# A change to a kernel

A Trainium2 kernel in raw Bass. Each change is traced through the code before it is run; then its result is given, and at the end why.

## The inputs

From the reference program:

~~~python
kernel_name = 'mk_sandwich_d1_jaxref_r4_087db0'
_drawn_inputs = setup_inputs
def setup_inputs(seed: int=0):
    np.random.seed(seed)
    _w = jnp.asarray
    def _L0_attn_setup():
        import jax, jax.numpy as jnp
        import numpy as np
        N_EMBED = 512
        N_HEAD = 16
        HEAD_DIM = N_EMBED // N_HEAD
        def _rotate(x):
            x1, x2 = jnp.split(x, 2, axis=-1)
            return jnp.concatenate((-x2, x1), axis=-1)
        key = jax.random.key(seed)
        k1, k2, k3 = jax.random.split(key, 3)
        B, T = (2, 512)
        x = jax.random.normal(k1, (B, T, N_EMBED), dtype=jnp.float32)
        w_attn = jax.random.normal(k2, ((N_HEAD + 2) * HEAD_DIM, N_EMBED), dtype=jnp.float32) * 0.02
        w_out = jax.random.normal(k3, (N_EMBED, N_EMBED), dtype=jnp.float32) * 0.02
        return {'x': x, 'w_attn': w_attn, 'w_out': w_out}
    _L0_attn_in = _L0_attn_setup()
    def _L0_ffn_setup():
        import jax, jax.numpy as jnp
        import numpy as np
        key = jax.random.key(seed)
        k1, k2, k3, k4 = jax.random.split(key, 4)
        B, S, D_IN, D_OUT = (4, 1024, 512, 512)
        x = jax.random.normal(k1, (B, S, D_IN), dtype=jnp.float32)
        weight = jax.random.normal(k2, (D_OUT, D_IN), dtype=jnp.float32) * 0.02
        scale_weight = jax.random.uniform(k3, (D_OUT,), dtype=jnp.float32, minval=0.5, maxval=1.5)
        bias = jax.random.normal(k4, (D_OUT,), dtype=jnp.float32) * 0.02
        return {'x': x, 'weight': weight, 'scale_weight': scale_weight, 'bias': bias}
    _L0_ffn_in = _L0_ffn_setup()
    _d = {'L0_attn_x': _L0_attn_in['x'], 'L0_attn_w_attn': _L0_attn_in['w_attn'], 'L0_attn_w_out': _L0_attn_in['w_out'], 'L0_ffn_weight': _L0_ffn_in['weight'], 'L0_ffn_scale_weight': _L0_ffn_in['scale_weight'], 'L0_ffn_bias': _L0_ffn_in['bias']}
    _x0 = _d['L0_attn_x']
    _d['L0_attn_x'] = jax.random.normal(jax.random.fold_in(jax.random.key(seed), 1), (1, 2048, 512), dtype=_x0.dtype)
    del _x0
    return _d
def setup_inputs(seed=0):
    import zlib
    import numpy as np
    out = dict(_drawn_inputs(seed))
    spreads = {}
    factors = {}
    for name, (base, spread) in spreads.items():
        noise = np.random.default_rng([zlib.crc32(name.encode()), seed]).standard_normal(out[name].shape)
        drawn = base * np.exp(spread * noise) if base else spread * noise
        out[name] = jnp.asarray(drawn.astype(out[name].dtype))
    for name, factor in factors.items():
        out[name] = (out[name] * factor).astype(out[name].dtype)
    return out
~~~

## The kernel

This version passes the check below. Parts that the changes do not touch are left out, as marked.

~~~python
from contextlib import ExitStack
import concourse.bass as bass
from concourse import mybir
F32 = mybir.dt.float32
F32R = mybir.dt.float32r
ALU = mybir.AluOpType
ACT = mybir.ActivationFunctionType
AX = mybir.AxisListType
P = 128
T = 2048
E = 512
D = 32
H = E // D
QKV = E + 2 * D
KE = E // P
TILES = T // P
QB = 512
NQB = T // QB
UT = QB // P
HG = P // D
NG = NQB * H // HG
KC = T // P
KB = T // QB
QROWS = 3 * D
MROW = QROWS
AROWS = QROWS + 2
SCALE = float(D) ** -0.5
EPS = 1e-5
PV_LAG = 4
PRING = 8
MAXUNITS = HG * UT * KB
MAX_PLAN = [0, 2, 6, 6, 3, 3, 6, 6, 6, 6, 6, 6, 6, 2, 0, 0]
assert sum(MAX_PLAN) == MAXUNITS and len(MAX_PLAN) == KC
TAKE_STEP = PV_LAG
FILLS = 3 * HG
def build(nc, x, w_qkv_t, w_out_t, w_ffn_t, ffn_scale, ffn_bias, cos, sin, eye, out):
    x_t = x.rearrange("b (t p) e -> p (b t) e", p=P)
    out_t = out.rearrange("b (t p) e -> p (b t) e", p=P)
    with ExitStack() as ctx:
        def sb(name, shape, dt=F32):
            return ctx.enter_context(nc.sbuf_tensor(name, shape, dt))
        def psum(name, shape):
            return ctx.enter_context(nc.psum_tensor(name, shape, F32))
        def sem(name):
            return ctx.enter_context(nc.semaphore(name))
        wout = sb("wout", [P, KE, E])
        wffn = sb("wffn", [P, KE, E])
        bias_b = sb("bias_b", [P, E])
# ... lines 49 to 57 left out
        k_op = sb("k_op", [AROWS, T], F32R)
        q_op = sb("q_op", [AROWS, 2, HG, QB], F32R)
        v_sb = sb("v_sb", [P, KC, D])
        probs = sb("probs", [P, PRING, HG * QB])
        pair_sum = sb("pair_sum", [P, 2, HG * QB])
        wqkv = pair_sum[:].rearrange("p b n -> p (b n)")[:, 0:KE * QKV].rearrange("p (k n) -> p k n", k=KE)
        max_part = sb("max_part", [P, HG * UT, KB])
        neg_max = sb("neg_max", [P, HG * UT])
        nm_hi = sb("nm_hi", [HG * UT, P], F32R)
        nm_lo = sb("nm_lo", [HG * UT, P], F32R)
        o_sb = sb("o_sb", [P, QB])
        den_sb = sb("den_sb", [P, QB])
        rden = sb("rden", [P, QB])
        def room(slot, n, size=E):
            return probs[:, slot, 0:n * size].rearrange("p (n e) -> p n e", n=n)
        x_in = [room(0, 4), room(1, 4)]
        xln = room(2, 4)
        xT = room(3, 2)
        q_rot = probs[:, 3, 2 * E:4 * E].rearrange("p (n e) -> p n e", n=2)
        rot_a = room(4, 1, E + D)[:, 0, :]
# ... lines 78 to 81 left out
        yn = probs[:, 2, 0:2 * E].rearrange("p (n e) -> p n e", n=2)
        xl2 = probs[:, 2, 2 * E:4 * E].rearrange("p (n e) -> p n e", n=2)
        x2T = probs[:, 3, 0:2 * E].rearrange("p (n e) -> p n e", n=2)
        zb = probs[:, 3, 2 * E:4 * E].rearrange("p (n e) -> p n e", n=2)
        att_t = room(4, 4)
        zn = probs[:, 5, 0:2 * E].rearrange("p (n e) -> p n e", n=2)
        o_t = probs[:, 5, 2 * E:4 * E].rearrange("p (n e) -> p n e", n=2)
        st_a = sb("st_a", [P, 4, 6])
        mv_a = sb("mv_a", [P, 4, 2])
        sd_a = sb("sd_a", [P, 4])
        rs_a = sb("rs_a", [P, 4])
        st_e = sb("st_e", [P, 3, 6])
        mv_e = sb("mv_e", [P, 3, 2, 2])
        sd_e = sb("sd_e", [P, 3, 2])
        rs_e = sb("rs_e", [P, 3, 2])
        nm_e = sb("nm_e", [P, 2])
        s_ps = psum("s_ps", [P, 2, 2 * QB])
        mx_ps = psum("mx_ps", [P, 2, QB])
        o_ps = psum("o_ps", [P, QB])
        den_ps = psum("den_ps", [P, QB])
        w_loaded = sem("w_loaded")
        t_loaded = sem("t_loaded")
        e_loaded = sem("e_loaded")
        x_loaded = [sem("x_loaded0"), sem("x_loaded1")]
# ... lines 106 to 108 left out
        stats_a = sem("stats_a")
        std_a = sem("std_a")
        normed = sem("normed")
        x_turned = sem("x_turned")
        xT_ready = sem("xT_ready")
        qkv_done = sem("qkv_done")
        v_taken = sem("v_taken")
# ... lines 116 to 120 left out
        mx_done = sem("mx_done")
        mx_reduced = sem("mx_reduced")
# ... lines 123 to 126 left out
        qk_done = sem("qk_done")
        exp_done = sem("exp_done")
# ... lines 129 to 132 left out
        den_taken = sem("den_taken")
# ... lines 134 to 138 left out
        y_stat = sem("y_stat")
# ... lines 140 to 148 left out
        x2_turned = sem("x2_turned")
        x2T_ready = sem("x2T_ready")
        z_done = sem("z_done")
        z_biased = sem("z_biased")
# ... lines 153 to 157 left out
        stored = [sem("stored0"), sem("stored1")]
        def wait(eng, s, n):
            if not isinstance(n, int) or n > 0:
                eng.wait_ge(s, n)
        def span(eng, first, last, end, body):
            for i in range(first):
                body(i)
            with eng.Fori(first, end - last) as i:
                body(i)
            for i in range(end - last, end):
                body(i)
        PAIRS = NG // 2
        SLOT_CHUNKS = NQB + 1
        def has(tile):
            return not isinstance(tile, int) or 0 <= tile < TILES
        block = ctx.enter_context(nc.Block())
        @block.sync
        def _(sp):
# ... lines 176 to 190 left out
            def fill(g, b):
                for h in range(HG):
                    rows = slice(h * D, (h + 1) * D)
                    for at, part in enumerate((q_hi, q_hi, q_lo)):
                        sp.dma_start(q_op[at * D:(at + 1) * D, b, h, :].bitcast(F32),
                                     part[rows, bass.ds(g, 1), :]).then_inc(q_filled[b], 16)
            def fill_max(g, b):
                wait(sp, neg_split, 2 * (g + 1))
                for at, part in enumerate((nm_hi, nm_lo)):
                    sp.dma_start(q_op[MROW + at:MROW + at + 1, b, :, :].rearrange("r h (u q) -> r (h u) q", u=UT)
                                 .bitcast(F32), part[:].bitcast(F32)).then_inc(m_filled, 16)
# ... lines 202 to 205 left out
            def turn(j):
                for b in range(2):
                    g = 2 * j + b
                    if isinstance(g, int) and g + 1 == NG:
                        break
                    wait(sp, qk_done, 2 * KC * g)
                    fill(g + 1, 1 - b)
                    fill_max(g + 1, 1 - b)
            span(sp, 1, 1, PAIRS, turn)
            sp.wait_ge(att_ready, NG)
            sp.wait_ge(pv_done, NG * KC)
            sp.wait_ge(pairs_summed, NG * KC // 2)
            def slots(j):
                for u in range(4):
# ... lines 220 to 233 left out
        def _(pool):
            nc.gpsimd.memset(ones[:], 1.0).then_inc(const_set, 1)
            nc.gpsimd.memset(eps[:], EPS).then_inc(const_set, 1)
            pool.wait_ge(const_set, 2)
            nc.gpsimd.memset(k_op[MROW:MROW + 2, :].bitcast(F32), 1.0).then_inc(const_set, 1)
            pool.wait_ge(e_loaded, 64)
            pool.wait_ge(const_set, 3)
            for k in range(KE):
                nc.gpsimd.tensor_tensor(wffn[:, k, :], wffn[:, k, :], scale_b[:], ALU.mult).then_inc(scaled, 1)
            def turn(j):
                for i in range(KC):
                    n = j * KC + i
                    wait(pool, exp_done, 4 * n + 4)
                    wait(pool, den_done, n - 1)
                    c = 2 * i % PRING
                    nc.gpsimd.tensor_tensor(pair_sum[:, i % 2, :], probs[:, c, :], probs[:, c + 1, :],
                                            ALU.add).then_inc(pairs_summed, 1)
            span(pool, 1, 1, PAIRS, turn)
            def slots(j):
                for u in range(4):
                    s = 4 * j + u
                    if has(s - 1):
                        t, r = s - 1, (u - 1) % 4
                        pool.wait_ge(y_normed, t + 1)
                        pool.wait_ge(xe_loaded[r], 16 * ((j if r < 3 else j - 1) + 1))
                        wait(pool, xl2_ready, t - 3)
                        wait(pool, o_ready, t - 3)
                        nc.gpsimd.tensor_tensor(x1[:, r, :], xe_in[:, r, :], yn[:, (u - 1) % 2, :],
                                                ALU.add).then_inc(x1_ready, 1)
                    if has(s - 4):
                        pool.wait_ge(zn_ready, s - 3)
                        wait(pool, stored[u % 2], 16 * (2 * j - 2 + u // 2))
                        nc.gpsimd.tensor_tensor(o_t[:, u % 2, :], x1[:, u, :], zn[:, u % 2, :],
                                                ALU.add).then_inc(o_ready, 1)
            span(pool, 1, 1, SLOT_CHUNKS, slots)
        @block.scalar
        def _(act):
            act.wait_ge(const_set, 3)
            def chunk(j):
                act.wait_ge(stats_a, j + 1)
                nc.scalar.activation(sd_a[:], mv_a[:, :, 1], ACT.Sqrt, bias=eps[:, 0:1]).then_inc(std_a, 1)
                def take_xT(u):
                    t = 4 * j + u
                    act.wait_ge(x_turned, t + 1)
                    wait(act, qkv_done, t - 1)
                    nc.scalar.activation(xT[:, u % 2, :], mx_ps[:, u % 2, :], ACT.Copy).then_inc(xT_ready, 1)
                def take_v(u):
                    t = 4 * j + u
                    act.wait_ge(qkv_done, t + 1)
                    nc.scalar.activation(v_sb[:, bass.ds(t, 1), :],
                                         s_ps[:, u % 2, E + D:QKV].unsqueeze(1), ACT.Copy).then_inc(v_taken, 1)
                def take_hi(u):
                    t = 4 * j + u
                    act.wait_ge(q_turned, t + 1)
                    nc.scalar.activation(q_hi[:, bass.ds(4 * j, 4), u * P:(u + 1) * P].bitcast(F32R),
                                         o_ps[:].rearrange("p (q n) -> p q n", q=KE), ACT.Copy).then_inc(hi_taken, 1)
                    nc.scalar.activation(k_op[0:QROWS, bass.ds(t * P, P)],
                                         den_ps[0:QROWS, 0:P], ACT.Copy).then_inc(hi_taken, 1)
                take_xT(0)
                take_xT(1)
                take_v(0)
                take_xT(2)
                take_v(1)
                take_hi(0)
                take_xT(3)
                take_v(2)
                take_hi(1)
                take_v(3)
                take_hi(2)
                take_hi(3)
            span(act, 1, 0, NQB, chunk)
            act.wait_ge(lo_taken, 2 * TILES)
            act.wait_ge(q_turned, TILES)
            def turn(j):
                for i in range(2 * KC):
                    b, c = divmod(i, KC)
                    if c == TAKE_STEP and not (isinstance(j, int) and j == 0 and b == 0):
                        act.wait_ge(den_done, (2 * j + b) * KC // 2)
                        wait(act, den_inv, 2 * j + b - 1)
                        nc.scalar.activation(den_sb[:], den_ps[:], ACT.Copy).then_inc(den_taken, 1)
                    n = j * 2 * KC + i
                    for p in range(2):
                        act.wait_ge(qk_done, 2 * n + p + 1)
                        if p == 0:
                            wait(act, pv_done, n - PRING + 1)
                            wait(act, pairs_summed, j * KC + (i // 2 - PRING // 2 + 1))
                        nc.scalar.activation(probs[:, i % PRING, p * 2 * QB:(p + 1) * 2 * QB], s_ps[:, p, :],
                                             ACT.Exp, scale=SCALE).then_inc(exp_done, 1)
            span(act, 1, 1, PAIRS, turn)
            act.wait_ge(den_done, NG * KC // 2)
            act.wait_ge(den_inv, NG - 1)
            nc.scalar.activation(den_sb[:], den_ps[:], ACT.Copy).then_inc(den_taken, 1)
            def std(stat, done, k, t, r):
                act.wait_ge(stat, t + 1)
                nc.scalar.activation(sd_e[:, k, r:r + 1], mv_e[:, k, r, 1:2], ACT.Sqrt,
                                     bias=eps[:, 0:1]).then_inc(done, 1)
            def slots(j):
                for u in range(4):
                    s = 4 * j + u
                    if has(s - 1):
                        std(y_stat, y_std, 0, s - 1, (u - 1) % 2)
                    if has(s - 2):
                        std(x1_stat, x1_std, 1, s - 2, u % 2)
                    if has(s - 3):
                        act.wait_ge(x2_turned, s - 2)
                        wait(act, z_done, s - 4)
                        nc.scalar.activation(x2T[:, (u - 3) % 2, :], mx_ps[:, (u - 3) % 2, :],
                                             ACT.Copy).then_inc(x2T_ready, 1)
                    if has(s - 4):
                        std(z_stat, z_std, 2, s - 4, u % 2)
                    if has(s - 1):
                        act.wait_ge(y_coef, s)
                        wait(act, x1_ready, s - 2)
                        nc.scalar.activation(yn[:, (u - 1) % 2, :], s_ps[:, (u - 1) % 2, 0:E], ACT.Identity,
                                             bias=nm_e[:, (u - 1) % 2:(u - 1) % 2 + 1],
                                             scale=rs_e[:, 0, (u - 1) % 2:(u - 1) % 2 + 1]).then_inc(y_normed, 1)
            span(act, 1, 1, SLOT_CHUNKS, slots)
        @block.vector
        def _(dve):
            dve.wait_ge(t_loaded, 48)
            CHUNK_STEPS = 3 + 1 + 4 * 4
            def chunk_pair(i):
                for b in range(2):
                    j = 2 * i + b
                    own = [CHUNK_STEPS * j]
                    def step(ins):
                        own[0] = own[0] + 1
                        ins.then_inc(dve_step, 1)
                    def settle():
                        dve.wait_ge(dve_step, own[0])
                    dve.wait_ge(x_loaded[b], 16 * (i + 1))
                    for u in range(4):
                        nc.vector.bn_stats(st_a[:, u, :], x_in[b][:, u, :])
                    nc.vector.drain()
                    for u in range(4):
                        ins = nc.vector.bn_aggr(mv_a[:, u, :], st_a[:, u, :])
                        if u < 3:
                            step(ins)
                        else:
                            ins.then_inc(stats_a, 1)
                    dve.wait_ge(std_a, j + 1)
                    step(nc.vector.reciprocal(rs_a[:], sd_a[:]))
                    settle()
                    for u in range(4):
                        wait(dve, x_turned, 4 * j + u - 3)
                        nc.vector.tensor_scalar(xln[:, u, :], x_in[b][:, u, :], mv_a[:, u, 0:1], rs_a[:, u:u + 1],
                                                ALU.subtract, ALU.mult).then_inc(normed, 1)
                    def rotate(u):
                        t = 4 * j + u
                        n = H + 1
                        src = s_ps[:, u % 2, 0:E + D].rearrange("p (h two d) -> p h two d", two=2, d=D // 2)
                        ra = rot_a.rearrange("p (h d) -> p h d", d=D)
                        rb = rot_b.rearrange("p (h two d) -> p h two d", two=2, d=D // 2)
                        cs = cos_sb[:, bass.ds(t, 1), :].to_broadcast([P, n, D])
                        sn = sin_sb[:, bass.ds(t, 1), :]
                        dve.wait_ge(qkv_done, t + 1)
                        dve.wait_ge(v_taken, t + 1)
                        settle()
                        step(nc.vector.tensor_tensor(
                            ra, s_ps[:, u % 2, 0:E + D].rearrange("p (h d) -> p h d", d=D), cs, ALU.mult))
                        for half in range(2):
                            step(nc.vector.tensor_tensor(
                                rb[:, :, half, :], src[:, :, 1 - half, :],
                                sn[:, :, half * D // 2:(half + 1) * D // 2].to_broadcast([P, n, D // 2]), ALU.mult))
                        settle()
                        wait(dve, q_turned, t - 1)
                        step(nc.vector.tensor_tensor(q_rot[:, u % 2, :], rot_a[:, 0:E], rot_b[:, 0:E], ALU.add))
                        nc.vector.tensor_tensor(k3[:, u % 2, :].rearrange("p (n d) -> p n d", n=3),
                                                rot_a[:, E:E + D].unsqueeze(1).to_broadcast([P, 3, D]),
                                                rot_b[:, E:E + D].unsqueeze(1).to_broadcast([P, 3, D]),
                                                ALU.add).then_inc(rotated, 1)
                        settle()
                        dve.wait_ge(rotated, t + 1)
                    def take_lo(u):
                        t = 4 * j + u
                        dve.wait_ge(hi_taken, 2 * t + 2)
                        at = (slice(None), bass.ds(4 * j, 4), slice(u * P, (u + 1) * P))
                        nc.vector.tensor_tensor(q_lo[at].bitcast(F32R), o_ps[:].rearrange("p (q n) -> p q n", q=KE),
                                                q_hi[at], ALU.subtract).then_inc(lo_taken, 1)
                        kl = k_op[D:2 * D, bass.ds(t * P, P)]
                        nc.vector.tensor_tensor(kl, den_ps[D:2 * D, 0:P], kl.bitcast(F32),
                                                ALU.subtract).then_inc(lo_taken, 1)
                    rotate(0)
                    rotate(1)
                    rotate(2)
                    take_lo(0)
                    rotate(3)
                    take_lo(1)
                    take_lo(2)
                    take_lo(3)
            span(dve, 1, 0, NQB // 2, chunk_pair)
            def reduce_units(g, first, count):
                for k in range(first, first + count):
                    n = g * MAXUNITS + k
                    dve.wait_ge(mx_done, n + 1)
                    nc.vector.tensor_reduce(max_part[:, k // KB, k % KB:k % KB + 1], mx_ps[:, k % 2, :], AX.X,
                                            ALU.max).then_inc(mx_reduced, 1)
            def negate(g):
                dve.wait_ge(mx_reduced, (g + 1) * MAXUNITS)
                wait(dve, neg_turned, g)
                nc.vector.tensor_reduce(neg_max[:], max_part[:], AX.X, ALU.max, negate=True).then_inc(neg_ready, 1)
            def split(g):
                dve.wait_ge(neg_turned, g + 1)
# ... lines 437 to 457 left out
            def turn(j):
                for b in range(2):
                    g = 2 * j + b
                    more = not (isinstance(g, int) and g + 1 == NG)
                    before = not (isinstance(g, int) and g == 0)
                    first = 0
                    for c in range(KC):
                        if c == TAKE_STEP and before:
                            take(g - 1)
                        if more:
                            reduce_units(g + 1, first, MAX_PLAN[c])
                            first += MAX_PLAN[c]
                            if MAX_PLAN[c] and first == MAXUNITS:
                                negate(g + 1)
                                split(g + 1)
                        if c == TAKE_STEP and before:
                            invert(g - 1)
                        if c == TAKE_STEP + 1 and before:
                            finish(g - 1)
# ... lines 477 to 480 left out
            def stats(src, k, r, stat, t):
                nc.vector.bn_stats(st_e[:, k, :], src)
                nc.vector.drain()
                nc.vector.bn_aggr(mv_e[:, k, r, :], st_e[:, k, :]).then_inc(stat, 1)
# ... lines 485 to 487 left out
            def slots(j):
                for u in range(4):
                    s = 4 * j + u
                    if has(s - 1):
                        t, r = s - 1, (u - 1) % 2
                        dve.wait_ge(y_done, t + 1)
                        wait(dve, y_normed, t - 1)
                        stats(s_ps[:, r, 0:E], 0, r, y_stat, t)
                    if has(s - 2):
                        t, r = s - 2, u % 2
                        dve.wait_ge(x1_ready, t + 1)
                        wait(dve, xl2_ready, t - 1)
                        stats(x1[:, (u - 2) % 4, :], 1, r, x1_stat, t)
                    if has(s - 4):
                        t, r = s - 4, u % 2
                        dve.wait_ge(z_done, t + 1)
                        wait(dve, zn_ready, t)
                        nc.vector.tensor_tensor(zb[:, r, :], s_ps[:, r, E:2 * E], bias_b[:], ALU.add).then_inc(z_biased, 1)
                        dve.wait_ge(z_biased, t + 1)
                        stats(zb[:, r, :], 2, r, z_stat, t)
                    if has(s - 1):
                        t, r = s - 1, (u - 1) % 2
                        dve.wait_ge(y_std, t + 1)
                        nc.vector.reciprocal(rs_e[:, 0, r:r + 1], sd_e[:, 0, r:r + 1]).then_inc(y_inv, 1)
                        dve.wait_ge(y_inv, t + 1)
                        nc.vector.tensor_scalar(nm_e[:, r:r + 1], mv_e[:, 0, r, 0:1], rs_e[:, 0, r:r + 1], -1.0,
# ... lines 514 to 530 left out
        def _(pe):
            def turn_tile(dst, src):
                for k in range(KE):
                    last = nc.tensor.transpose(dst[:, k * P:(k + 1) * P], src[:, k * P:(k + 1) * P], ident[:])
                return last
            pe.wait_ge(t_loaded, 48)
            pe.wait_ge(w_loaded, 16)
            def chunk(j):
                def turn_x(u):
                    t = 4 * j + u
                    pe.wait_ge(normed, t + 1)
                    wait(pe, xT_ready, t - 1)
                    turn_tile(mx_ps[:, u % 2, :], xln[:, u, :]).then_inc(x_turned, 1)
                def project(u):
                    t = 4 * j + u
                    pe.wait_ge(xT_ready, t + 1)
                    wait(pe, rotated, t - 1)
                    wait(pe, v_taken, t - 1)
                    for cols in (slice(0, E), slice(E, QKV)):
                        for k in range(KE):
                            last = nc.tensor.matmul(s_ps[:, u % 2, cols], xT[:, u % 2, k * P:(k + 1) * P],
                                                    wqkv[:, k, cols], start=(k == 0), stop=(k == KE - 1))
                    last.then_inc(qkv_done, 1)
                def turn_qk(u):
                    t = 4 * j + u
                    pe.wait_ge(rotated, t + 1)
                    wait(pe, lo_taken, 2 * t)
                    turn_tile(o_ps[:], q_rot[:, u % 2, :])
                    nc.tensor.transpose(den_ps[0:QROWS, 0:P], k3[:, u % 2, :], ident[:]).then_inc(q_turned, 1)
                turn_x(0)
                turn_x(1)
                project(0)
                turn_x(2)
                project(1)
                turn_qk(0)
                turn_x(3)
                project(2)
                turn_qk(1)
                project(3)
                turn_qk(2)
                turn_qk(3)
            span(pe, 1, 0, NQB, chunk)
            def max_units(g, b, first, count):
                for k in range(first, first + count):
                    h, u, kb = k // (UT * KB), k // KB % UT, k % KB
                    n = g * MAXUNITS + k
                    wait(pe, mx_reduced, n - 1)
                    nc.tensor.matmul(mx_ps[:, k % 2, :], q_op[0:QROWS, b, h, u * P:(u + 1) * P],
                                     k_op[0:QROWS, kb * QB:(kb + 1) * QB], start=True, stop=True).then_inc(mx_done, 1)
            def turn_max(g):
                pe.wait_ge(neg_ready, g + 1)
                nc.tensor.transpose(mx_ps[0:HG * UT, 0, 0:P], neg_max[:], ident[:]).then_inc(neg_turned, 1)
            def scores(n, b, c, p):
                wait(pe, exp_done, 2 * n + p - 1)
                for h in (2 * p, 2 * p + 1):
                    last = nc.tensor.matmul(s_ps[:, p, (h % 2) * QB:(h % 2 + 1) * QB], k_op[:, c * P:(c + 1) * P],
                                            q_op[:, b, h, :], start=True, stop=True)
                last.then_inc(qk_done, 1)
            def weighted_sum(n, c):
                pe.wait_ge(exp_done, 2 * n + 2)
                for h in range(HG):
                    last = nc.tensor.matmul(o_ps[h * D:(h + 1) * D, :], v_sb[:, c, :],
                                            probs[:, c % PRING, h * QB:(h + 1) * QB],
                                            start=(c == 0), stop=(c == KC - 1))
                last.then_inc(pv_done, 1)
            def total(n, i):
                pe.wait_ge(pairs_summed, n + 1)
                for h in range(HG):
                    last = nc.tensor.matmul(den_ps[h * D:(h + 1) * D, :], ones[:],
                                            pair_sum[:, i % 2, h * QB:(h + 1) * QB],
                                            start=(i == 0), stop=(i == KC // 2 - 1))
                last.then_inc(den_done, 1)
            def lagged(g, c):
                if c == 0:
                    wait(pe, o_taken, g)
                    wait(pe, den_taken, g)
                weighted_sum(g * KC + c, c)
                if c % 2:
                    total(g * (KC // 2) + c // 2, c // 2)
            pe.wait_ge(const_set, 3)
            pe.wait_ge(lo_taken, 2 * TILES)
            pe.wait_ge(hi_taken, 2 * TILES)
            pe.wait_ge(q_filled[0], 16 * FILLS)
            max_units(0, 0, 0, MAXUNITS)
            turn_max(0)
            def turn(j):
                for b in range(2):
                    g = 2 * j + b
                    more = not (isinstance(g, int) and g + 1 == NG)
                    first = 0
                    pe.wait_ge(m_filled, 32 * (g + 1))
                    for c in range(KC):
                        scores(g * KC + c, b, c, 0)
                        count = MAX_PLAN[c] if more else 0
                        if count and first == 0:
                            pe.wait_ge(q_filled[1 - b], 16 * FILLS * (j + 1 + b))
                            pe.wait_ge(neg_split, 2 * (g + 1))
                        max_units(g + 1, 1 - b, first, count // 2)
                        scores(g * KC + c, b, c, 1)
                        max_units(g + 1, 1 - b, first + count // 2, count - count // 2)
                        first += count
                        if count and first == MAXUNITS:
                            turn_max(g + 1)
                        if c >= PV_LAG:
                            lagged(g, c - PV_LAG)
                        elif not (isinstance(g, int) and g == 0):
                            lagged(g - 1, KC + c - PV_LAG)
            span(pe, 1, 1, PAIRS, turn)
            for c in range(KC - PV_LAG, KC):
                lagged(NG - 1, c)
            pe.wait_ge(scaled, KE)
            pe.wait_ge(e_loaded, 64)
            def slots(j):
                for u in range(4):
                    s = 4 * j + u
                    if has(s - 3):
                        t = s - 3
                        pe.wait_ge(xl2_ready, t + 1)
                        wait(pe, x2T_ready, t - 1)
                        turn_tile(mx_ps[:, (u - 3) % 2, :], xl2[:, (u - 3) % 2, :]).then_inc(x2_turned, 1)
                    if has(s):
                        pe.wait_ge(att_loaded[u], 16 * (j + 1))
                        wait(pe, y_normed, s - 1)
                        for k in range(KE):
                            last = nc.tensor.matmul(s_ps[:, u % 2, 0:E], att_t[:, u, k * P:(k + 1) * P],
                                                    wout[:, k, :], start=(k == 0), stop=(k == KE - 1))
                        last.then_inc(y_done, 1)
                    if has(s - 3):
                        t, r = s - 3, (u - 3) % 2
                        pe.wait_ge(x2T_ready, t + 1)
                        wait(pe, z_biased, t - 1)
                        for k in range(KE):
                            last = nc.tensor.matmul(s_ps[:, r, E:2 * E], x2T[:, r, k * P:(k + 1) * P],
                                                    wffn[:, k, :], start=(k == 0), stop=(k == KE - 1))
                        last.then_inc(z_done, 1)
            span(pe, 1, 1, SLOT_CHUNKS, slots)
def kernel(**inputs):
# ... lines 668 to 674 left out
    def by_tile(a):
        return np.ascontiguousarray(a.reshape(TILES, P, D).transpose(1, 0, 2))
# ... lines 677 to 688 left out
    args = [nc.dram_tensor(n, a.shape, mybir.dt.from_np(a.dtype), kind="ExternalInput").ap() for n, a in arrays.items()]
    out = nc.dram_tensor("out", (1, T, E), F32, kind="ExternalOutput").ap()
# ... lines 691 to 694 left out
~~~

## The check

Each version is built for the chip and then run in the instruction-level simulator with its race detector on. The run must end, and the outputs must be finite and agree with the reference within bounds. A version can fail by a data race, a semaphore race, a deadlock, NaN or inf, wrong values, a read of memory that it has not written, or a refusal by the build. The simulator fills memory that was never written with NaN and refuses most reads of bytes that still belong to an earlier tile.

## Change 1, to the kernel above

~~~diff
--- before.py
+++ after.py
@@ -28,8 +28,8 @@
 EPS = 1e-5
 PV_LAG = 4
 PRING = 8
-MAXUNITS = HG * UT * KB
-MAX_PLAN = [0, 2, 6, 6, 3, 3, 6, 6, 6, 6, 6, 6, 6, 2, 0, 0]
+MAXUNITS = HG * UT * KB // 2
+MAX_PLAN = [0, 1, 3, 3, 2, 2, 3, 3, 3, 3, 3, 3, 2, 1, 0, 0]
 assert sum(MAX_PLAN) == MAXUNITS and len(MAX_PLAN) == KC
 TAKE_STEP = PV_LAG
 FILLS = 3 * HG
@@ -61,7 +61,7 @@
         probs = sb("probs", [P, PRING, HG * QB])
         pair_sum = sb("pair_sum", [P, 2, HG * QB])
         wqkv = pair_sum[:].rearrange("p b n -> p (b n)")[:, 0:KE * QKV].rearrange("p (k n) -> p k n", k=KE)
-        max_part = sb("max_part", [P, HG * UT, KB])
+        max_part = sb("max_part", [P, HG * UT, KB // 2])
         neg_max = sb("neg_max", [P, HG * UT])
         nm_hi = sb("nm_hi", [HG * UT, P], F32R)
         nm_lo = sb("nm_lo", [HG * UT, P], F32R)
@@ -71,7 +71,7 @@
         def room(slot, n, size=E):
             return probs[:, slot, 0:n * size].rearrange("p (n e) -> p n e", n=n)
         x_in = [room(0, 4), room(1, 4)]
-        xln = room(2, 4)
+        xln = [room(2, 4), room(6, 4)]
         xT = room(3, 2)
         q_rot = probs[:, 3, 2 * E:4 * E].rearrange("p (n e) -> p n e", n=2)
         rot_a = room(4, 1, E + D)[:, 0, :]
@@ -95,8 +95,8 @@
         sd_e = sb("sd_e", [P, 3, 2])
         rs_e = sb("rs_e", [P, 3, 2])
         nm_e = sb("nm_e", [P, 2])
-        s_ps = psum("s_ps", [P, 2, 2 * QB])
-        mx_ps = psum("mx_ps", [P, 2, QB])
+        s_ps = psum("s_ps", [P, 2, QB])
+        mx_ps = psum("mx_ps", [P, 2, 2 * QB])
         o_ps = psum("o_ps", [P, QB])
         den_ps = psum("den_ps", [P, QB])
         w_loaded = sem("w_loaded")
@@ -162,8 +162,9 @@
         def span(eng, first, last, end, body):
             for i in range(first):
                 body(i)
-            with eng.Fori(first, end - last) as i:
-                body(i)
+            if end - last > first:
+                with eng.Fori(first, end - last) as i:
+                    body(i)
             for i in range(end - last, end):
                 body(i)
         PAIRS = NG // 2
@@ -208,7 +209,7 @@
                     g = 2 * j + b
                     if isinstance(g, int) and g + 1 == NG:
                         break
-                    wait(sp, qk_done, 2 * KC * g)
+                    wait(sp, qk_done, HG * KC * g)
                     fill(g + 1, 1 - b)
                     fill_max(g + 1, 1 - b)
             span(sp, 1, 1, PAIRS, turn)
@@ -243,7 +244,7 @@
             def turn(j):
                 for i in range(KC):
                     n = j * KC + i
-                    wait(pool, exp_done, 4 * n + 4)
+                    wait(pool, exp_done, 2 * HG * (n + 1))
                     wait(pool, den_done, n - 1)
                     c = 2 * i % PRING
                     nc.gpsimd.tensor_tensor(pair_sum[:, i % 2, :], probs[:, c, :], probs[:, c + 1, :],
@@ -269,19 +270,20 @@
         @block.scalar
         def _(act):
             act.wait_ge(const_set, 3)
-            def chunk(j):
+            def deviation(j):
                 act.wait_ge(stats_a, j + 1)
                 nc.scalar.activation(sd_a[:], mv_a[:, :, 1], ACT.Sqrt, bias=eps[:, 0:1]).then_inc(std_a, 1)
+            def chunk(j):
                 def take_xT(u):
                     t = 4 * j + u
                     act.wait_ge(x_turned, t + 1)
                     wait(act, qkv_done, t - 1)
-                    nc.scalar.activation(xT[:, u % 2, :], mx_ps[:, u % 2, :], ACT.Copy).then_inc(xT_ready, 1)
+                    nc.scalar.activation(xT[:, u % 2, :], s_ps[:, u % 2, :], ACT.Copy).then_inc(xT_ready, 1)
                 def take_v(u):
                     t = 4 * j + u
                     act.wait_ge(qkv_done, t + 1)
                     nc.scalar.activation(v_sb[:, bass.ds(t, 1), :],
-                                         s_ps[:, u % 2, E + D:QKV].unsqueeze(1), ACT.Copy).then_inc(v_taken, 1)
+                                         mx_ps[:, u % 2, E + D:QKV].unsqueeze(1), ACT.Copy).then_inc(v_taken, 1)
                 def take_hi(u):
                     t = 4 * j + u
                     act.wait_ge(q_turned, t + 1)
@@ -295,13 +297,16 @@
                 take_xT(2)
                 take_v(1)
                 take_hi(0)
+                if not (isinstance(j, int) and j == NQB - 1):
+                    deviation(j + 1)
                 take_xT(3)
                 take_v(2)
                 take_hi(1)
                 take_v(3)
                 take_hi(2)
                 take_hi(3)
-            span(act, 1, 0, NQB, chunk)
+            deviation(0)
+            span(act, 1, 1, NQB, chunk)
             act.wait_ge(lo_taken, 2 * TILES)
             act.wait_ge(q_turned, TILES)
             def turn(j):
@@ -312,12 +317,12 @@
                         wait(act, den_inv, 2 * j + b - 1)
                         nc.scalar.activation(den_sb[:], den_ps[:], ACT.Copy).then_inc(den_taken, 1)
                     n = j * 2 * KC + i
-                    for p in range(2):
-                        act.wait_ge(qk_done, 2 * n + p + 1)
-                        if p == 0:
+                    for h in range(HG):
+                        act.wait_ge(qk_done, HG * n + h + 1)
+                        if h == 0:
                             wait(act, pv_done, n - PRING + 1)
                             wait(act, pairs_summed, j * KC + (i // 2 - PRING // 2 + 1))
-                        nc.scalar.activation(probs[:, i % PRING, p * 2 * QB:(p + 1) * 2 * QB], s_ps[:, p, :],
+                        nc.scalar.activation(probs[:, i % PRING, h * QB:(h + 1) * QB], s_ps[:, h % 2, :],
                                              ACT.Exp, scale=SCALE).then_inc(exp_done, 1)
             span(act, 1, 1, PAIRS, turn)
             act.wait_ge(den_done, NG * KC // 2)
@@ -337,51 +342,53 @@
                     if has(s - 3):
                         act.wait_ge(x2_turned, s - 2)
                         wait(act, z_done, s - 4)
-                        nc.scalar.activation(x2T[:, (u - 3) % 2, :], mx_ps[:, (u - 3) % 2, :],
+                        nc.scalar.activation(x2T[:, (u - 3) % 2, :], s_ps[:, (u - 3) % 2, :],
                                              ACT.Copy).then_inc(x2T_ready, 1)
                     if has(s - 4):
                         std(z_stat, z_std, 2, s - 4, u % 2)
                     if has(s - 1):
                         act.wait_ge(y_coef, s)
                         wait(act, x1_ready, s - 2)
-                        nc.scalar.activation(yn[:, (u - 1) % 2, :], s_ps[:, (u - 1) % 2, 0:E], ACT.Identity,
+                        nc.scalar.activation(yn[:, (u - 1) % 2, :], mx_ps[:, (u - 1) % 2, 0:E], ACT.Identity,
                                              bias=nm_e[:, (u - 1) % 2:(u - 1) % 2 + 1],
                                              scale=rs_e[:, 0, (u - 1) % 2:(u - 1) % 2 + 1]).then_inc(y_normed, 1)
             span(act, 1, 1, SLOT_CHUNKS, slots)
         @block.vector
         def _(dve):
             dve.wait_ge(t_loaded, 48)
-            CHUNK_STEPS = 3 + 1 + 4 * 4
+            NORM_STEPS = 3 + 1
+            CHUNK_STEPS = NORM_STEPS + 4 * 4
             def chunk_pair(i):
                 for b in range(2):
                     j = 2 * i + b
-                    own = [CHUNK_STEPS * j]
+                    own = [0 if isinstance(j, int) and j == 0 else CHUNK_STEPS * j + NORM_STEPS]
                     def step(ins):
                         own[0] = own[0] + 1
                         ins.then_inc(dve_step, 1)
                     def settle():
                         dve.wait_ge(dve_step, own[0])
-                    dve.wait_ge(x_loaded[b], 16 * (i + 1))
-                    for u in range(4):
-                        nc.vector.bn_stats(st_a[:, u, :], x_in[b][:, u, :])
-                    nc.vector.drain()
-                    for u in range(4):
-                        ins = nc.vector.bn_aggr(mv_a[:, u, :], st_a[:, u, :])
-                        if u < 3:
-                            step(ins)
-                        else:
-                            ins.then_inc(stats_a, 1)
-                    dve.wait_ge(std_a, j + 1)
-                    step(nc.vector.reciprocal(rs_a[:], sd_a[:]))
-                    settle()
-                    for u in range(4):
-                        wait(dve, x_turned, 4 * j + u - 3)
-                        nc.vector.tensor_scalar(xln[:, u, :], x_in[b][:, u, :], mv_a[:, u, 0:1], rs_a[:, u:u + 1],
-                                                ALU.subtract, ALU.mult).then_inc(normed, 1)
+                    def normalise(i, b):
+                        dve.wait_ge(x_loaded[b], 16 * (i + 1))
+                        for u in range(4):
+                            nc.vector.bn_stats(st_a[:, u, :], x_in[b][:, u, :])
+                        nc.vector.drain()
+                        for u in range(4):
+                            ins = nc.vector.bn_aggr(mv_a[:, u, :], st_a[:, u, :])
+                            if u < 3:
+                                step(ins)
+                            else:
+                                ins.then_inc(stats_a, 1)
+                        dve.wait_ge(std_a, 2 * i + b + 1)
+                        step(nc.vector.reciprocal(rs_a[:], sd_a[:]))
+                        settle()
+                        wait(dve, x_turned, 4 * (2 * i + b) - 4)
+                        for u in range(4):
+                            nc.vector.tensor_scalar(xln[b][:, u, :], x_in[b][:, u, :], mv_a[:, u, 0:1],
+                                                    rs_a[:, u:u + 1], ALU.subtract, ALU.mult).then_inc(normed, 1)
                     def rotate(u):
                         t = 4 * j + u
                         n = H + 1
-                        src = s_ps[:, u % 2, 0:E + D].rearrange("p (h two d) -> p h two d", two=2, d=D // 2)
+                        src = mx_ps[:, u % 2, 0:E + D].rearrange("p (h two d) -> p h two d", two=2, d=D // 2)
                         ra = rot_a.rearrange("p (h d) -> p h d", d=D)
                         rb = rot_b.rearrange("p (h two d) -> p h two d", two=2, d=D // 2)
                         cs = cos_sb[:, bass.ds(t, 1), :].to_broadcast([P, n, D])
@@ -390,7 +397,7 @@
                         dve.wait_ge(v_taken, t + 1)
                         settle()
                         step(nc.vector.tensor_tensor(
-                            ra, s_ps[:, u % 2, 0:E + D].rearrange("p (h d) -> p h d", d=D), cs, ALU.mult))
+                            ra, mx_ps[:, u % 2, 0:E + D].rearrange("p (h d) -> p h d", d=D), cs, ALU.mult))
                         for half in range(2):
                             step(nc.vector.tensor_tensor(
                                 rb[:, :, half, :], src[:, :, 1 - half, :],
@@ -413,20 +420,24 @@
                         kl = k_op[D:2 * D, bass.ds(t * P, P)]
                         nc.vector.tensor_tensor(kl, den_ps[D:2 * D, 0:P], kl.bitcast(F32),
                                                 ALU.subtract).then_inc(lo_taken, 1)
+                    if isinstance(i, int) and j == 0:
+                        normalise(0, 0)
                     rotate(0)
                     rotate(1)
+                    if not (isinstance(i, int) and j == NQB - 1):
+                        normalise(i + b, 1 - b)
                     rotate(2)
                     take_lo(0)
                     rotate(3)
                     take_lo(1)
                     take_lo(2)
                     take_lo(3)
-            span(dve, 1, 0, NQB // 2, chunk_pair)
+            span(dve, 1, 1, NQB // 2, chunk_pair)
             def reduce_units(g, first, count):
                 for k in range(first, first + count):
                     n = g * MAXUNITS + k
                     dve.wait_ge(mx_done, n + 1)
-                    nc.vector.tensor_reduce(max_part[:, k // KB, k % KB:k % KB + 1], mx_ps[:, k % 2, :], AX.X,
+                    nc.vector.tensor_reduce(max_part[:, k // 2, k % 2:k % 2 + 1], mx_ps[:, k % 2, :], AX.X,
                                             ALU.max).then_inc(mx_reduced, 1)
             def negate(g):
                 dve.wait_ge(mx_reduced, (g + 1) * MAXUNITS)
@@ -492,7 +503,7 @@
                         t, r = s - 1, (u - 1) % 2
                         dve.wait_ge(y_done, t + 1)
                         wait(dve, y_normed, t - 1)
-                        stats(s_ps[:, r, 0:E], 0, r, y_stat, t)
+                        stats(mx_ps[:, r, 0:E], 0, r, y_stat, t)
                     if has(s - 2):
                         t, r = s - 2, u % 2
                         dve.wait_ge(x1_ready, t + 1)
@@ -502,7 +513,7 @@
                         t, r = s - 4, u % 2
                         dve.wait_ge(z_done, t + 1)
                         wait(dve, zn_ready, t)
-                        nc.vector.tensor_tensor(zb[:, r, :], s_ps[:, r, E:2 * E], bias_b[:], ALU.add).then_inc(z_biased, 1)
+                        nc.vector.tensor_tensor(zb[:, r, :], mx_ps[:, r, E:2 * E], bias_b[:], ALU.add).then_inc(z_biased, 1)
                         dve.wait_ge(z_biased, t + 1)
                         stats(zb[:, r, :], 2, r, z_stat, t)
                     if has(s - 1):
@@ -535,12 +546,12 @@
                 return last
             pe.wait_ge(t_loaded, 48)
             pe.wait_ge(w_loaded, 16)
-            def chunk(j):
+            def chunk(j, b):
                 def turn_x(u):
                     t = 4 * j + u
                     pe.wait_ge(normed, t + 1)
                     wait(pe, xT_ready, t - 1)
-                    turn_tile(mx_ps[:, u % 2, :], xln[:, u, :]).then_inc(x_turned, 1)
+                    turn_tile(s_ps[:, u % 2, :], xln[b][:, u, :]).then_inc(x_turned, 1)
                 def project(u):
                     t = 4 * j + u
                     pe.wait_ge(xT_ready, t + 1)
@@ -548,7 +559,7 @@
                     wait(pe, v_taken, t - 1)
                     for cols in (slice(0, E), slice(E, QKV)):
                         for k in range(KE):
-                            last = nc.tensor.matmul(s_ps[:, u % 2, cols], xT[:, u % 2, k * P:(k + 1) * P],
+                            last = nc.tensor.matmul(mx_ps[:, u % 2, cols], xT[:, u % 2, k * P:(k + 1) * P],
                                                     wqkv[:, k, cols], start=(k == 0), stop=(k == KE - 1))
                     last.then_inc(qkv_done, 1)
                 def turn_qk(u):
@@ -569,25 +580,30 @@
                 project(3)
                 turn_qk(2)
                 turn_qk(3)
-            span(pe, 1, 0, NQB, chunk)
-            def max_units(g, b, first, count):
-                for k in range(first, first + count):
-                    h, u, kb = k // (UT * KB), k // KB % UT, k % KB
-                    n = g * MAXUNITS + k
-                    wait(pe, mx_reduced, n - 1)
-                    nc.tensor.matmul(mx_ps[:, k % 2, :], q_op[0:QROWS, b, h, u * P:(u + 1) * P],
-                                     k_op[0:QROWS, kb * QB:(kb + 1) * QB], start=True, stop=True).then_inc(mx_done, 1)
+            def chunk_pair(i):
+                for b in range(2):
+                    chunk(2 * i + b, b)
+            span(pe, 1, 0, NQB // 2, chunk_pair)
+            def max_half(g, b, k2):
+                k, half = divmod(k2, 2)
+                h, u, kb = k // (2 * UT), k // 2 % UT, k % 2
+                if half == 0:
+                    wait(pe, mx_reduced, g * MAXUNITS + k - 1)
+                keys = (kb * 2 + half) * QB
+                mm = nc.tensor.matmul(mx_ps[:, k % 2, half * QB:(half + 1) * QB],
+                                      q_op[0:QROWS, b, h, u * P:(u + 1) * P], k_op[0:QROWS, keys:keys + QB],
+                                      start=True, stop=True)
+                if half == 1:
+                    mm.then_inc(mx_done, 1)
             def turn_max(g):
                 pe.wait_ge(neg_ready, g + 1)
                 nc.tensor.transpose(mx_ps[0:HG * UT, 0, 0:P], neg_max[:], ident[:]).then_inc(neg_turned, 1)
-            def scores(n, b, c, p):
-                wait(pe, exp_done, 2 * n + p - 1)
-                for h in (2 * p, 2 * p + 1):
-                    last = nc.tensor.matmul(s_ps[:, p, (h % 2) * QB:(h % 2 + 1) * QB], k_op[:, c * P:(c + 1) * P],
-                                            q_op[:, b, h, :], start=True, stop=True)
-                last.then_inc(qk_done, 1)
+            def scores(n, b, c, h):
+                wait(pe, exp_done, HG * n + h - 1)
+                nc.tensor.matmul(s_ps[:, h % 2, :], k_op[:, c * P:(c + 1) * P], q_op[:, b, h, :],
+                                 start=True, stop=True).then_inc(qk_done, 1)
             def weighted_sum(n, c):
-                pe.wait_ge(exp_done, 2 * n + 2)
+                pe.wait_ge(exp_done, HG * (n + 1))
                 for h in range(HG):
                     last = nc.tensor.matmul(o_ps[h * D:(h + 1) * D, :], v_sb[:, c, :],
                                             probs[:, c % PRING, h * QB:(h + 1) * QB],
@@ -603,15 +619,18 @@
             def lagged(g, c):
                 if c == 0:
                     wait(pe, o_taken, g)
-                    wait(pe, den_taken, g)
                 weighted_sum(g * KC + c, c)
+            def lagged_total(g, c):
                 if c % 2:
+                    if c == 1:
+                        wait(pe, den_taken, g)
                     total(g * (KC // 2) + c // 2, c // 2)
             pe.wait_ge(const_set, 3)
             pe.wait_ge(lo_taken, 2 * TILES)
             pe.wait_ge(hi_taken, 2 * TILES)
             pe.wait_ge(q_filled[0], 16 * FILLS)
-            max_units(0, 0, 0, MAXUNITS)
+            for k2 in range(2 * MAXUNITS):
+                max_half(0, 0, k2)
             turn_max(0)
             def turn(j):
                 for b in range(2):
@@ -620,24 +639,32 @@
                     first = 0
                     pe.wait_ge(m_filled, 32 * (g + 1))
                     for c in range(KC):
-                        scores(g * KC + c, b, c, 0)
-                        count = MAX_PLAN[c] if more else 0
+                        count = 2 * MAX_PLAN[c] if more else 0
                         if count and first == 0:
                             pe.wait_ge(q_filled[1 - b], 16 * FILLS * (j + 1 + b))
                             pe.wait_ge(neg_split, 2 * (g + 1))
-                        max_units(g + 1, 1 - b, first, count // 2)
-                        scores(g * KC + c, b, c, 1)
-                        max_units(g + 1, 1 - b, first + count // 2, count - count // 2)
-                        first += count
-                        if count and first == MAXUNITS:
+                        if c >= PV_LAG:
+                            late = (g, c - PV_LAG)
+                        else:
+                            late = (g - 1, KC + c - PV_LAG) if not (isinstance(g, int) and g == 0) else None
+                        given = 0
+                        for at in range(HG + 2):
+                            if at < HG:
+                                scores(g * KC + c, b, c, at)
+                            elif late and at == HG:
+                                lagged(*late)
+                            elif late:
+                                lagged_total(*late)
+                            for _ in range(count * (at + 1) // (HG + 2) - given):
+                                max_half(g + 1, 1 - b, first)
+                                first += 1
+                            given = count * (at + 1) // (HG + 2)
+                        if count and first == 2 * MAXUNITS:
                             turn_max(g + 1)
-                        if c >= PV_LAG:
-                            lagged(g, c - PV_LAG)
-                        elif not (isinstance(g, int) and g == 0):
-                            lagged(g - 1, KC + c - PV_LAG)
             span(pe, 1, 1, PAIRS, turn)
             for c in range(KC - PV_LAG, KC):
                 lagged(NG - 1, c)
+                lagged_total(NG - 1, c)
             pe.wait_ge(scaled, KE)
             pe.wait_ge(e_loaded, 64)
             def slots(j):
@@ -647,12 +674,12 @@
                         t = s - 3
                         pe.wait_ge(xl2_ready, t + 1)
                         wait(pe, x2T_ready, t - 1)
-                        turn_tile(mx_ps[:, (u - 3) % 2, :], xl2[:, (u - 3) % 2, :]).then_inc(x2_turned, 1)
+                        turn_tile(s_ps[:, (u - 3) % 2, :], xl2[:, (u - 3) % 2, :]).then_inc(x2_turned, 1)
                     if has(s):
                         pe.wait_ge(att_loaded[u], 16 * (j + 1))
                         wait(pe, y_normed, s - 1)
                         for k in range(KE):
-                            last = nc.tensor.matmul(s_ps[:, u % 2, 0:E], att_t[:, u, k * P:(k + 1) * P],
+                            last = nc.tensor.matmul(mx_ps[:, u % 2, 0:E], att_t[:, u, k * P:(k + 1) * P],
                                                     wout[:, k, :], start=(k == 0), stop=(k == KE - 1))
                         last.then_inc(y_done, 1)
                     if has(s - 3):
@@ -660,7 +687,7 @@
                         pe.wait_ge(x2T_ready, t + 1)
                         wait(pe, z_biased, t - 1)
                         for k in range(KE):
-                            last = nc.tensor.matmul(s_ps[:, r, E:2 * E], x2T[:, r, k * P:(k + 1) * P],
+                            last = nc.tensor.matmul(mx_ps[:, r, E:2 * E], x2T[:, r, k * P:(k + 1) * P],
                                                     wffn[:, k, :], start=(k == 0), stop=(k == KE - 1))
                         last.then_inc(z_done, 1)
             span(pe, 1, 1, SLOT_CHUNKS, slots)
~~~

### Trace

1. Hunks in order.
 - `MAXUNITS` 64→32, with a new `MAX_PLAN`.
 - `max_part` becomes [P,16,2].
 - `xln` becomes slots 2 and 6 of `probs`.
 - `s_ps` shrinks to [P,2,512] and `mx_ps` grows to [P,2,1024].
 - `span` skips an empty Fori.
 - sync waits `qk_done` at `HG * KC * g`; pool waits `exp_done` at `2 * HG * (n + 1)`.
 - ACT: `deviation` is split off and issued a chunk early; `take_xT`/`take_v` swap PSUM tensors; exp runs per head; the epilogue swaps tensors.
 - DVE: `normalise` is moved between `rotate(1)` and `rotate(2)`, with new `own` bases; reduces are 1024 wide; the epilogue swaps tensors.
 - PE: `chunk(j, b)`, `chunk_pair`, `max_half`, per-head `scores`, split `lagged`/`lagged_total`, interleaving, epilogue swap.

2. PSUM shapes. `s_ps` is 2×2 KiB and `mx_ps` is 2×4 KiB; with `o_ps` and `den_ps` the banks are 2+4+1+1 = 8, as before. `project` writes columns 0:512 and 512:576 of one `mx_ps` slot, so each matmul stays in one bank. `max_half` writes 512 columns at `half*QB`, one bank. The DVE reduce reads 1024 contiguous fp32 over two banks; the Trainium skill's advanced page says trn2 can read several PSUM banks in one instruction.

3. Plan. 1+3+3+2+2 = 11, six threes make 29, then 2 and 1 make 32; length 16. The assert holds. For k=31: h=3, u=3, kb=1, keys 1024 and 1536. `max_part[:, 15, 1]` is its target, and k//2 = 4h+u, the column order that `neg_max` had before.

4. Max handshake. Unit n in slot k%2 needs unit n-2 reduced: `wait(pe, mx_reduced, g * MAXUNITS + k - 1)` gives 30 for k=31, g=0. MAXUNITS is even, so parity carries over groups. Does `mx_done`, attached only to half 1, cover half 0? The TensorE page states that matmuls start and complete in program order, so it does. Half 1 has no wait, yet it belongs to the slot half 0 already cleared for reuse. `turn_max` writes slot 0 after `neg_ready`, which follows all 32 reduces. The next group's first half is behind `pe.wait_ge(neg_split, 2 * (g + 1))`, reached at c=1 with `first == 0`. That wait now comes before `scores` of c=1; neither it nor `q_filled` depends on those scores (the fill needs `qk_done` 64g, group g-1 finished). No cycle there.

5. Score handshake. With m = 4n+h, slot h%2 was last read by exp m-2, and `exp_done >= m-1` covers exps 0..m-2. At n=0: h=0,1 skip, h=2 waits 1, h=3 waits 2. ACT waits `HG*n+h+1`. The ring wait is at h==0 only, before all four writes of that slot. `weighted_sum` waits 4(n+1). Pool pair n needs two chunks, 8 exps: 8(n+1). Sync needs group g-1 scored: 4*16*g. Every consumer shown counts the new rate.

6. PE distribution. For count=6 (c=2) the running totals over `at`=0..5 are 1,2,3,4,5,6; for count=4 they are 0,1,2,2,3,4. Each ends at count. `first` reaches 64 at c=13, where count is 2, so `turn_max` is issued; DVE reaches 32 at c=13 too and issues `negate`/`split`. In the last group `more` is False and nothing is given.

7. Can c=4 of a middle group deadlock? Units 0..6 come at c=1..3. At c=4 PE issues halves 14,15 (unit 7, waiting 6 units reduced) before `lagged(g, 0)` waits `o_taken` g. DVE has reduced 0..6 before `take(g-1)`, whose inputs PE finished at c=3. Then DVE reduces 7,8, and PE has the rest after `lagged`. ACT at step 4 waits `den_done` 8g, issued by PE at c=3, and `den_inv` g-1 from the previous group. `invert` needs that ACT copy. The bodies of `take`, `invert`, `finish` are left out, but their positions are unchanged. The order is acyclic in the printed lines.

8. Does moving the `den_taken` wait to c==1 expose `den_ps`? The first write of `den_ps` in a group is `total` under `if c % 2`, so at c==1, i=0, immediately after `wait(pe, den_taken, g)`. It is covered. The tail calls both functions for c=12..15.

9. Projection on DVE. NQB//2 = 2, so `span(dve, 1, 1, 2)` runs pairs 0 and 1 as ints, with no loop. Normalise calls: chunk 0 at the start; j=0 → (0,1), chunk 1; j=1 → (1,0), chunk 2; j=2 → (1,1), chunk 3; j=3 none. `x_loaded` waits are [0]16, [1]16, [0]32, [1]32. `x_turned` waits are skip, 0, 4, 8, which free buffers 0 and 1 before rewriting. Steps: j=0 counts 0+4+8+4+8 = 24 = 20+4; j=1 ends at 44; j=2 at 64; j=3 at 80. The bases 24, 44, 64 agree.

10. Statistics buffers. `mv_a`, `rs_a`, `sd_a` remain single. Chunk 1's `bn_aggr` follows chunk 0's tensor_scalars on the same in-order DVE queue, with waits of two rotates between. ACT rewrites `sd_a` only after `stats_a` 2, issued after the reciprocal was settled. `rs_a` is settled before its use as a pointer scalar, and the last `bn_aggr` is covered by `std_a`. The read-after-write warning of the VectorE page is met.

11. Does `deviation(j + 1)` stall ACT against DVE? ACT reaches it after `take_hi(0)`, which needs `q_turned` 1: PE has `project(1)` then `turn_qk(0)`, needing `rotated` 1. DVE reaches `normalise` after `rotate(1)`, needing `v_taken` 2, already issued by ACT. DVE then gets `std_a` 2, does chunk 1, and `rotate(2)` waits on `project(2)`, which needs `normed` 4, `xT_ready` 3 and `rotated` 1. `take_xT(3)`, later on ACT, is not needed for that. For chunk 2, `x_loaded[0]` 32 depends on `load_x`, left out; `normed` 4 exists long before. ACT span: chunk 0, loop 1..2, chunk 3 int, so `deviation` runs four times.

12. PE chunks: `chunk_pair(0)`, then Fori(1,2), with `xln[b]` for chunk 2i+b, the buffer that `normalise` filled. Slot 6 of `probs` in the projection: its printed names are only `xln[1]`; lines 78 to 81 (holding names such as `rot_b` and `k3`) are left out, so their slots cannot be checked. Exps write slot 6 only after ACT's `q_turned` 16, behind the last `turn_x`.

13. Phase edges with swapped tensors. First `max_half` on `mx_ps`: the last readers are `take_v` and `rotate`; `lo_taken` 32 follows `rotate(3)`, which waited `v_taken`. First `scores` on `s_ps`: the last reader is `take_xT`, and each `project` waited `xT_ready`. Epilogue: y on `mx_ps` follows the last `split`, through `m_filled` 512; x2 on `s_ps` follows all exps through `weighted_sum`. y and z use columns 0:512 and 512:1024 of a slot, separate banks, so ACT reading y beside PE writing z does not collide.

14. Weighing. No printed line gives a wrong count, an uncovered rewrite or a cycle. The riskiest new access is `xln[1]` in slot 6, whose visible lifetime is closed by the `x_turned` wait and ACT's `q_turned` wait; the unseen room names are the remaining doubt. The forecast is that the version runs to the end and agrees with the reference.

Verdict before the run: it passes the check (chance of passing: 87 in 100).

### Result

The version passed the check.

## Why change 1 passed

A near version deadlocked:

~~~text
DeadlockException: Deadlock detected!
simulate(): machine quiescent with 37 timeline(s) still parked — deadlock:
  The program has branches, so an instruction said to be still to come may never run.
  Core 0: ACT is stuck at I-2305 (EventSemaphore, just before kernel.py:330): den_done (Sem131) is 126 and must be >= 128. Everything found on this core that adds to it has run; PE I-6652 (Matmult, kernel.py:615) is the last in program order.
  Core 0: PE is stuck at I-6676 (Matmult, kernel.py:681): att_loaded0 (Sem140) is 0 and must be >= 16. SP I-253 (DMACopy, kernel.py:227) would a
~~~

From that version to this one:

~~~diff
--- before.py
+++ after.py
@@ -665,4 +665,5 @@
             for c in range(KC - PV_LAG, KC):
                 lagged(NG - 1, c)
+                lagged_total(NG - 1, c)
             pe.wait_ge(scaled, KE)
             pe.wait_ge(e_loaded, 64)
~~~

The place easiest to break is the split of the lagged work. Before the change, `lagged` itself called `total`; now `total` runs only through `lagged_total`, so every caller of `lagged` must call both.

In `turn` both are called, at `at == HG` and at the next trip. After `turn`, the tail runs `c` = 12..15, and `lagged_total(NG - 1, c)` issues totals for the odd values 13 and 15. Over the run `den_done` reaches 16·8 = 128, which ACT's `act.wait_ge(den_done, NG * KC // 2)` demands.

The near version lacks only that tail line. Its totals stop at 15·8 + 6 = 126, exactly the message: `den_done` "is 126 and must be >= 128", and everything found that adds to it has run. ACT then never makes the last `den_taken` copy. PE is parked at `att_loaded0`, likely because the DMA that would fill it waits on the last group's output; the message is cut there and the SP lines are partly left out.

The deciding rule, that a wait needs as many increments as it counts, comes from the code and is confirmed by the message. The moved `den_taken` wait also holds, since `total` first writes `den_ps` at `c == 1`, directly after it.

The trace in hindsight. The forecast was right. Step 8 decided it: "The tail calls both functions for c=12..15" names the line whose absence deadlocks the near version, though the step did not count `den_done` to 128. Step 11 leaves out one wait: `rotate(2)` also waits for `v_taken` 3, which ACT gives in `take_v(2)`, behind `take_xT(3)`. So `take_xT(3)` is needed for the rotate, though not for `project(2)`; it waits only for `x_turned` 4 and `qkv_done` 2, so no cycle follows. Step 7 rested on the left-out `take`, `invert` and `finish`, step 11 on `load_x` for chunk 2, and step 12 on the left-out room names for slot 6. The pass settles these for the simulator: no cycle over `o_taken`, `den_taken` and `den_inv`, and no conflict seen on `xln[1]`. A run on the chip is not run.

To carry over. When a helper that carried two jobs is split in two, check every caller, the tail after the loop included, and recount the final semaphore value against its last wait (here 16·8 = 128).
